# A change to a kernel

A Trainium2 kernel in raw Bass for eight cores. Each change is traced through the code before it is run; then its result is given, and at the end why.

## The inputs

From the reference program:

~~~python
kernel_name = 'mk_decoder_postln_d2_seqx_r8_7922b2'
~~~

The reference program's inputs, by name, type and shape, before any split over the cores:

~~~text
x: float32 [4, 256, 256]
itok_BxS_13_99985: int32 [4, 256]
ctx_2048: float32 [4, 256, 256]
pos_BxS2: int32 [4, 256]
itok_BxS_4096_4607: int32 [4, 256]
L0_attn_W_in: float32 [256, 1024]
L0_attn_conv_w: float32 [512, 1, 3]
L0_attn_conv_b: float32 [512]
L0_attn_W_x: float32 [512, 160]
L0_attn_W_dt: float32 [128, 512]
L0_attn_b_dt: float32 [512]
L0_attn_A_log: float32 [512, 16]
L0_attn_D: float32 [512]
L0_attn_W_out: float32 [512, 256]
L0_ffn_in_gamma: float32 [256]
L0_ffn_in_beta: float32 [256]
L0_ffn_agg_w: float32 [256, 256]
L0_ffn_agg_b: float32 [256]
L0_ffn_pn_gamma: float32 [256]
L0_ffn_pn_beta: float32 [256]
L0_ffn_d1_w: float32 [256, 1024]
L0_ffn_d1_b: float32 [1024]
L0_ffn_d2_w: float32 [1024, 256]
L0_ffn_d2_b: float32 [256]
L0_ffn_bc_w: float32 [256, 256]
L0_ffn_bc_b: float32 [256]
L0_ffn_gate_w: float32 [256, 256]
L0_ffn_gate_b: float32 [256]
L0_ffn_out_gamma: float32 [256]
L0_ffn_out_beta: float32 [256]
L1_attn_in_proj_w: float32 [10304, 256]
L1_attn_conv_w: float32 [6144, 1, 4]
L1_attn_conv_b: float32 [6144]
L1_attn_dt_bias: float32 [64]
L1_attn_A_log: float32 [64]
L1_attn_D: float32 [64]
L1_attn_norm_w: float32 [4096]
L1_attn_out_proj_w: float32 [256, 4096]
L1_xattn_Wq: float32 [2048, 256]
L1_xattn_Wk: float32 [512, 256]
L1_xattn_Wv: float32 [512, 256]
L1_xattn_Wo: float32 [256, 2048]
L1_xattn_q_norm_w: float32 [128]
L1_xattn_k_norm_w: float32 [128]
L1_ffn_router_weight: float32 [8, 256]
L1_ffn_gate_up_proj: float32 [8, 352, 256]
L1_ffn_down_proj: float32 [8, 256, 176]
L1_ffn_sh_gate_w: float32 [704, 256]
L1_ffn_sh_up_w: float32 [704, 256]
L1_ffn_sh_down_w: float32 [256, 704]
L1_ffn_shared_gate_w: float32 [1, 256]
~~~

## The kernel

This version passes the check below. Parts that the changes do not touch are left out, as marked.

~~~python
from contextlib import ExitStack
import numpy as np
import concourse.bass as bass
from concourse import mybir
F32 = mybir.dt.float32
F32R = mybir.dt.float32r
BF16 = mybir.dt.bfloat16
I32 = mybir.dt.int32
U32 = mybir.dt.uint32
ALU = mybir.AluOpType
ACT = mybir.ActivationFunctionType
AX = mybir.AxisListType
P = 128
CORES = 8
BATCH, SEQ, DM = 4, 256, 256
PAIR = CORES // BATCH
TOK = SEQ
# ... lines 18 to 23 stand in the diff
SI = SH * SP
QH, KVH, HD = 16, 4, 128
REP = QH // KVH
NE, IM, ISH = 8, 176, 704
FH = 1024
K_STEPS = 4
# ... lines 30 to 46 left out
class Link:
    def __init__(self, eng, sem):
        self.eng, self.sem, self.n = eng, sem, 0
    def mark(self, ins):
        self.n = self.n + 1
        return ins.then_inc(self.sem, 1)
    def wait(self, but=0):
        self.eng.wait_ge(self.sem, self.n - but)
    def __call__(self, ins):
        self.mark(ins)
        self.wait()
# ... lines 58 to 61 left out
def rsqrt_seed(v, link, out, half, sign=1):
    magic = 0x5F3759DF - (1 << 22) - (1 << 31 if sign < 0 else 0)
    link(v.tensor_scalar(out.bitcast(I32), half.bitcast(I32), -0.5, float(magic), ALU.mult, ALU.add))
def half_of(v, half, var, eps, scale=1.0):
    return v.tensor_scalar(half, var, 0.5 * scale, 0.5 * eps, ALU.mult, ALU.add)
def rsqrt_on_vector(v, link, out, var, tmp, eps, scale=1.0):
# ... lines 68 to 73 stand in the diff
    rsqrt_seed(v, link, out, half, sign=-1)
    for _ in range(NEWTON):
        for c in each:
            link.wait(but=n - 1)
            link.mark(v.scalar_tensor_tensor(out=part[:, c], in0=out[:, c], scalar=half[:, c], in1=out[:, c], op0=ALU.mult, op1=ALU.mult))
        for c in each:
            link.wait(but=n - 1)
            link.mark(v.scalar_tensor_tensor(out=out[:, c], in0=part[:, c], scalar=1.5, in1=out[:, c], op0=ALU.subtract, op1=ALU.mult))
    link.wait()
def rsqrt_wide(v, link, out, half, tmp):
    part, _ = tmp
# ... lines 85 to 87 left out
        link(v.scalar_tensor_tensor(out=part, in0=part, scalar=-1.0, in1=half, op0=ALU.mult, op1=ALU.mult))
        link(v.scalar_tensor_tensor(out=out, in0=part, scalar=1.5, in1=out, op0=ALU.add, op1=ALU.mult))
def rsqrt_through_psum(v, link, out, half, part):
    rsqrt_seed(v, link, out, half)
    for _ in range(NEWTON):
        link(v.scalar_tensor_tensor(out=part, in0=half, scalar=-1.0, in1=out, op0=ALU.mult, op1=ALU.mult))
        link(v.tensor_tensor(part, part, out, ALU.mult))
        link(v.scalar_tensor_tensor(out=out, in0=part, scalar=1.5, in1=out, op0=ALU.add, op1=ALU.mult))
# ... lines 96 to 107 left out
class Shared:
    def __init__(self, nc, ctx, out):
        sb = lambda name, shape, dt=F32: ctx.enter_context(nc.sbuf_tensor(name, shape, dt))
        self.nc, self.ctx, self.out = nc, ctx, out
        self.stored = self.sem("stored")
        self.all = Tokens(sb, "x", NT, parts=True)
        self.own = Tokens(sb, "own", 1, parts=False)
        self.ahead_loaded = {stage: self.sem(f"ahead_{stage}") for stage in Ahead.STAGES}
        self.half = sb("half", [P, PAIR])
# ... lines 117 to 125 left out
        self.half_ident_made = self.sem("half_ident_made")
        self.stats = sb("stats", [P, NT, 6])
# ... lines 128 to 134 stand in the diff
    def bring_in(self, act, function):
        act.activation(self.looked_at[:, self.looks:self.looks + 1], self.ones[:, 0:1], function)
        self.looks = self.looks + 1
# ... lines 138 to 140 left out
    def tmp(self, n, parts=P):
        return [self.rs_tmp[0:parts, k, 0:n] for k in range(2)]
class PostNorm:
    def __init__(self, sh, tag, x, banks, order=(0, 1)):
        self.sh, self.x, self.banks, self.order = sh, x, banks, order[0:x.n]
# ... lines 146 to 151 stand in the diff
    def add_up(self, v, link, t):
        tok, sh = self.x.tok, self.sh
# ... lines 154 to 160 stand in the diff
    def split(self, v):
        for t in range(self.x.n):
            part = (slice(None), slice(None), slice(t * P, (t + 1) * P))
# ... lines 164 to 167 left out
    def vector(self, v, add=None, one_by_one=False):
        sh, tok, n = self.sh, self.x.tok, self.x.n
        link = Link(v, self.link)
        if one_by_one:
            for t in self.order:
                self.add_up(v, link, t)
        else:
            for t in range(n):
                v.wait_ge(self.y_ready, t + 1)
                link.mark(add(t) if add else v.tensor_tensor(tok[:, t, :], tok[:, t, :], sh.psum[:, self.banks[t], 0:DM], ALU.add))
            for t in range(n):
# ... lines 179 to 188 stand in the diff
        pe.wait_ge(self.y_ready, self.x.n)
        self.sh.keep_clock(pe, spare, busy[0])
# ... lines 191 to 193 left out
    def turn(self, pe, t):
        pe.wait_ge(self.normed, self.order.index(t) + 1)
# ... lines 196 to 199 left out
    def wait_feat(self, eng):
        eng.wait_ge(self.x_feat_ready, self.x.n)
# ... lines 202 to 207 stand in the diff
        act.wait_ge(self.turned, self.order.index(t) + 1)
        act.activation(self.x.feat[:, :, t * P:(t + 1) * P],
                       self.sh.psum[:, self.banks[t], 0:DM].rearrange("p (c n) -> p c n", c=KC),
                       ACT.Copy).then_inc(self.x_feat_ready, 1)
# ... lines 212 to 223 left out
def stage_mamba(nc, sh, io):
    with ExitStack() as ctx:
        def sb(name, shape, dt=F32):
            return ctx.enter_context(nc.sbuf_tensor(name, shape, dt))
# ... lines 228 to 243 left out
        s = sh.sem
# ... lines 245 to 253 left out
            "dt_mm", "dt_positive", "abs_made", "log_done", "dt_ready", "dtu_ready"))
        b_loaded = [s(f"m_b_loaded{i}") for i in range(MS // PIECE)]
# ... lines 256 to 261 stand in the diff
        first_made, rest_made, second_made, third_made = (s("m_" + n) for n in (
            "first_made", "rest_made", "second_made", "third_made"))
        sh.kv_hi_made, ctx_hi_made, ctx_lo_made = (s("m_" + n) for n in ("kv_hi_made", "ctx_hi_made", "ctx_lo_made"))
# ... lines 265 to 267 left out
        norm = PostNorm(sh, "m", sh.all, banks=(0, 1))
        psum = sh.psum
# ... lines 270 to 323 left out
            sh.thought.load(sp, io)
        @block.gpsimd
# ... lines 326 to 331 stand in the diff
            def take_first(q):
                w, piece = piece_at(q)
# ... lines 334 to 337 left out
            def read_far_out(n):
# ... lines 339 to 342 left out
                else:
                    pool.wait_ge(summed, FAR[j - 1] + 1)
# ... lines 345 to 360 left out
        def split_late(pool):
            hi, lo = sh.attention.ctx_parts
            sh.experts.wait(pool)
# ... lines 364 to 370 left out
        sh.split_late = split_late
        @block.tensor
        def _(pe):
# ... lines 374 to 412 left out
            for n in range(MS):
# ... lines 414 to 416 left out
                for h, part in enumerate(HALVES):
# ... lines 418 to 426 left out
                    elif h == 1:
                        mm.then_inc(summed, 1)
# ... lines 429 to 438 left out
            for t in range(NT):
                for k in range(MC // 2, MC):
                    mm = output(k, t)
                mm.then_inc(norm.y_ready, 1)
# ... lines 443 to 448 left out
        def _(act):
# ... lines 450 to 452 left out
            def step(m, exists):
                if exists(0):
                    act.wait_ge(proj_done, m + 1)
                    act.activation(acc[:, m, :], psum[:, m, 0:TOK], ACT.Identity, bias=small[:, col["conv_b"]][:, m:m + 1],
                                   scale=small[:, col["conv_w"]][:, 3 * m + 1:3 * m + 2]).then_inc(acc_made, 1)
# ... lines 458 to 462 left out
            act.activation(flat_a, small[:, col["a_log"]], ACT.Exp).then_inc(a_ready, 1)
# ... lines 464 to 467 left out
            for h, part in enumerate(HALVES):
                for m in range(part.start, part.stop):
                    act.wait_ge(dt_mm, m + 1)
                    act.activation(soft[:, m, :], psum[:, m, 0:TOK], ACT.Abs,
                                   bias=small[:, col["b_dt"]][:, m:m + 1]).then_inc(abs_made, 1)
                act.wait_ge(abs_made, part.stop)
                act.activation(soft[:, part, :], soft[:, part, :], ACT.Exp, scale=-1.0).then_inc(ln_ready, 1)
            for h, part in enumerate(HALVES):
                act.wait_ge(ln_ready, h + 1)
                act.activation(soft[:, part, :], soft[:, part, :], ACT.Ln, bias=1.0).then_inc(log_done, 1)
# ... lines 478 to 485 left out
            for n in range(MS):
# ... lines 487 to 495 left out
                if n == 0:
                    sh.thought_up.wait(act)
                if n == SUMS_FROM:
                    sh.thought_down.wait(act)
# ... lines 500 to 509 left out
                act.activation(gate[:, part, :], gate[:, part, :], ACT.Silu).then_inc(gate_done, 1)
            for q in range(PARTED, 2 * PARTED):
# ... lines 512 to 517 stand in the diff
            link = Link(v, v_link)
            w = small[:, col["conv_w"]]
            v.wait_ge(small_loaded, 16)
# ... lines 521 to 527 left out
            sh.thought_small.wait(v)
# ... lines 529 to 551 left out
            flat = lambda tile, slot: tile[:, slot, :, :].rearrange("p m n -> p (m n)")
# ... lines 553 to 563 left out
            def read_out(n):
# ... lines 565 to 567 left out
                if k >= 2:
                    v.wait_ge(summed, near[k - 2] + 1)
                for tiles in [slice(0, MC)] if n < MS - 1 else HALVES:
                    shape = [P, tiles.stop - tiles.start, TOK]
                    v.tensor_tensor(read[:, k % 2, tiles, :], state[:, n % SLOTS, tiles, :],
                                    psum[:, C + k % 2, 0:TOK].unsqueeze(1).broadcast_to(shape), ALU.mult).then_inc(read_ready, 1)
# ... lines 574 to 586 left out
            v.tensor_scalar(th.d2_mean[:, :], th.d2_mean[:, :], 1.0 / DM, None, ALU.mult).then_inc(means_made, 1)
# ... lines 588 to 590 left out
        sh.came = norm
        return block
ROPE = HD // 2
KT = 2 * SEQ // P
NS = KT + REP
NTAB = KT + 1
# ... lines 597 to 602 left out
class Rope:
# ... lines 604 to 607 left out
    def scratch(self, sh, sb):
# ... lines 609 to 614 left out
        self.reduced, self.looked_up, self.minus_made, self.made, self.quarter_made, self.folded = (sh.sem("r_" + n) for n in (
            "reduced", "looked_up", "minus_made", "made", "quarter_made", "folded"))
    def angles(self, v, link):
        arg, pos_f = self.arg, self.pos_f
        shape = [P, NTAB, ROPE]
        self.group.wait(v)
# ... lines 621 to 632 left out
        link(v.scalar_tensor_tensor(out=rem[:, :, :], in0=self.cyc[:, :, :], scalar=-(PI_1, PI_2, PI_3)[part],
                                    in1=(rem if part else self.arg)[:, :, :], op0=ALU.mult, op1=ALU.add))
# ... lines 635 to 660 left out
class Ahead:
    STAGES = ("positions", "ids", "thought_small", "thought_up", "thought_down", "experts", "thought", "attention_split", "ssd_d", "ssd", "attention", "moe")
    def __init__(self, sh, stage, ctx, side=None):
        self.nc, self.ctx, self.side, self.loaded, self.loads = sh.nc, ctx, side, sh.ahead_loaded[stage], []
    def plain(self, name, shape, dt=F32):
        return self.ctx.enter_context(self.nc.sbuf_tensor(name, shape, dt, side=self.side))
    def tile(self, source, shape, spread=False, dt=F32):
# ... lines 668 to 675 left out
    def wait(self, eng):
        eng.wait_ge(self.loaded, 16 * len(self.loads))
# ... lines 678 to 707 left out
    sh.thought_small = Ahead(sh, "thought_small", ctx, side="right")
# ... lines 709 to 713 left out
    sh.ctx_feat, sh.ctx_own = w.tile("ctx_feat", [P, KC, BATCH, SEQ]), w.tile("ctx_own", [P, KC, SEQ])
# ... lines 715 to 724 left out
    late.ctx_val, late.ms = late.plain("a_ctx_val", [P, KVH, NT, HD]), late.plain("a_ms", [P, KVH, NS])
# ... lines 726 to 739 left out
    w.agg_w, w.bc_w, w.gate_w = (w.tile("f_" + n, [P, KC, DM]) for n in ("agg_w", "bc_w", "gate_w"))
# ... lines 741 to 749 left out
class Triple:
    def __init__(self, group, name, raw, k, n):
        self.n = k * n
        flat = lambda t: t[:, :, :].rearrange("p k n -> p (k n)")
        tiles = [group.plain(f"{name}_part{i}", [P, k, n], BF16) for i in range(3)]
        self.rest = flat(raw)
        self.tiles, self.parts = tiles, [flat(t) for t in tiles]
# ... lines 757 to 779 left out
def stage_token_experts(nc, sh, io):
    FC = SEQ // P
    sh.attention_late = ahead_attention(sh, sh.ctx)
    sh.half_ident = sh.ctx.enter_context(nc.sbuf_tensor("half_ident", [P, PAIR, P], F32))
    sh.ssd_ctx = ExitStack()
    sh.ssd = ahead_ssd(sh, sh.ssd_ctx)
    with ExitStack() as ctx:
        def sb(name, shape, dt=F32):
            return ctx.enter_context(nc.sbuf_tensor(name, shape, dt))
# ... lines 789 to 792 left out
        s = sh.sem
        own_ready, v_link = s("e_own_ready"), s("e_v_link")
        came = sh.came
# ... lines 796 to 798 left out
        norm = PostNorm(sh, "e", sh.all, banks=(6, 7), order=(1, 0))
        psum, ctxw = sh.psum, sh.ctx_feat
        steps = [(e, f) for e in range(NEX) for f in range(FC)]
        BANKS, BIAS = 5, th.BIAS
        block = Programs()
        @block.sync
        def _(sp):
            came.wait_feat(sp)
# ... lines 807 to 809 left out
        def _(pool):
            came.wait_feat(pool)
            sh.rope.quarter_turn(pool)
            ssd_constants(pool, sh.ssd, tri, const)
            shape = [P, PAIR, P]
            pool.tensor_tensor(sh.half_ident[:, :, :], sh.ident[:, :].unsqueeze(1).broadcast_to(shape),
                               sh.half[:, :].unsqueeze(2).broadcast_to(shape), ALU.mult).then_inc(sh.half_ident_made, 1)
# ... lines 817 to 819 left out
        def _(pe):
            sh.experts.wait(pe)
# ... lines 822 to 829 left out
            for t in norm.order:
                for j in range(NEX * FC):
                    if t == norm.order[0]:
                        pe.wait_ge(hid_done, j + 1)
                    mm = pe.matmul(psum[:, 6 + t, 0:DM], hid[:, j, t * P:(t + 1) * P], ctxw[:, j % FC, j // FC, :],
                                   start=j == 0, stop=j == NEX * FC - 1)
                mm.then_inc(norm.y_ready, 1)
            norm.turn(pe, norm.order[0])
        @block.scalar
        def _(act):
            for j in range(len(steps)):
# ... lines 841 to 847 stand in the diff
            rope = sh.rope
            wide = lambda e: mask[:, e, :].unsqueeze(1).broadcast_to([P, KC, TOK])
            came.wait_feat(v)
# ... lines 851 to 863 left out
            total = psum[:, BIAS, 3 * FH // P:3 * FH // P + 1]
            link.mark(v.scalar_tensor_tensor(out=th.d2_bias[:, :], in0=total.broadcast_to([P, KC]), scalar=-1.0 / DM,
                                             in1=th.small[:, th.col["d2_b"]], op0=ALU.mult, op1=ALU.add))
            link.mark(v.tensor_scalar(th.d2_bias_mean[:, :], total, 1.0 / DM, None, ALU.mult))
            link(v.tensor_reduce(th.d1_bias[:, :], triples(psum, BIAS, FH // P), AX.X, ALU.add))
# ... lines 869 to 875 stand in the diff
        return block
def stage_thought(nc, sh, io):
    HC = FH // P
    with sh.thought_ctx as ctx:
        def sb(name, shape, dt=F32):
            return ctx.enter_context(nc.sbuf_tensor(name, shape, dt))
        a, x, came = sh.thought, sh.all, sh.came
# ... lines 883 to 885 left out
        cen, sq, u, biased = (sb("f_" + n, [P, KC]) for n in ("cen", "sq", "u", "biased"))
        last_and_beta = sb("f_last_and_beta", [P, KC, 2])
        u_rest, u_parts = sb("f_u_rest", [P, KC]), sb("f_u_parts", [P, KC, 3], BF16)
        sq_sum, thought_sum, mean, dot = (sb("f_" + n, [P, 1]) for n in ("sq_sum", "thought_sum", "mean", "dot"))
        two_rs = sb("f_rs", [P, 2])
        rs, other_rs = two_rs[:, 0:1], two_rs[:, 1:2]
        agg_bias, down = sb("f_agg_bias", [P, KC]), sb("f_down", [P, KC])
        pre, hid, hid_rest, dots = (sb("f_" + n, [P, HC]) for n in ("pre", "hid", "hid_rest", "dots"))
        hid_parts = sb("f_hid_parts", [P, HC, 3], BF16)
        s = sh.sem
        v_link = s("f_v_link")
        u_ready, sq_ready, thought_summed, pre_ready, hid_ready, dot_ready, thought_ready = (s("f_" + n) for n in (
# ... lines 898 to 903 stand in the diff
        norm = PostNorm(sh, "f", x, banks=(0, 1))
        psum = sh.psum
        last = x.feat[:, :, SEQ - 1]
        SUM, UP, DOWN, MEAN, GATE, BC, X_BETA = 0, 1, 2, 3, 4, 5, 7
        total, step_mean = psum[:, SUM, 0:1], psum[:, MEAN, 0:1]
# ... lines 909 to 911 left out
        def _(pe):
# ... lines 913 to 928 left out
            a.wait(pe)
            pe.wait_ge(came.x_feat_ready, 1)
            sums(total, last).then_inc(summed, 1)
            pe.wait_ge(sq_ready, 1)
            sums(total, sq_sum[:, :]).then_inc(summed, 1)
# ... lines 934 to 940 left out
            sums(total, thought_sum[:, :]).then_inc(summed, 1)
            came.turn(pe, came.order[1])
            for i in range(K_STEPS):
                pe.wait_ge(sq_ready, i + 2)
                sums(total, sq_sum[:, :]).then_inc(summed, 1)
                pe.wait_ge(u_ready, i + 2)
                column_product(pe, triples(psum, UP, HC), a.d1, u_parts, HC, KC).then_inc(up_mm, 1)
                if i == 0:
                    came.wait_feat(pe)
# ... lines 950 to 957 left out
            for k in range(KC):
                mm = pe.matmul(psum[:, BC, 0:DM], thought[:, k:k + 1].broadcast_to([P, P]), a.bc_w[:, k, :],
                               start=False, stop=k == KC - 1, skip_group_check=True)
            mm.then_inc(bc_mm, 1)
            for part in range(2 * NT):
                add_beta(part)
# ... lines 964 to 977 stand in the diff
            link = Link(v, v_link)
            vec = lambda name: small[:, col[name]]
            minus_mean = lambda out, src: v.scalar_tensor_tensor(out=out, in0=total.broadcast_to([P, KC]), scalar=-1.0 / DM,
                                                                 in1=src, op0=ALU.mult, op1=ALU.add)
            def squares():
                v.scalar_tensor_tensor(out=sq[:, :], in0=cen[:, :], scalar=1.0, in1=cen[:, :], op0=ALU.mult, op1=ALU.mult,
# ... lines 984 to 990 stand in the diff
            link(minus_mean(cen[:, :], last))
# ... lines 992 to 1003 stand in the diff
                                   op0=ALU.mult, op1=ALU.add, accum_out=thought_sum[:, :]).then_inc(thought_summed, 1)
            came.normalise(v, other, other_rs)
            v.wait_ge(summed, 3)
            link.mark(v.tensor_scalar(mean[:, :], total, 1.0 / DM, None, ALU.mult))
            link(minus_mean(cen[:, :], thought[:, :]))
            for i in range(K_STEPS):
# ... lines 1010 to 1035 left out
            for t in range(NT):
                link.mark(v.tensor_tensor(mixed[:, t, :], gate[:, t, :], psum[:, BC, 0:DM], ALU.mult))
            for t in range(NT):
                link.wait(but=1)
                link.mark(v.tensor_tensor(mixed[:, t, :], mixed[:, t, :], x.tok[:, t, :], ALU.add))
            for t in range(NT):
# ... lines 1042 to 1054 stand in the diff
            norm.vector(v, add=lambda t: v.scalar_tensor_tensor(out=x.tok[:, t, :], in0=mixed[:, t, :], scalar=sh.rstd[:, t:t + 1],
                                                                in1=psum[:, X_BETA, t * DM:(t + 1) * DM], op0=ALU.mult, op1=ALU.add))
        sh.came = norm
# ... lines 1058 to 1066 left out
def read_kv(act, sh, bank, sq, first, g, val, done):
# ... lines 1068 to 1070 left out
    act.activation(val[:, g, :, :], kv_tiles(sh, bank)[:, :, HD:2 * HD], ACT.Copy).then_inc(done, 1)
class ContextKV:
    BANK = 0
    def __init__(self, sh, scratch):
        self.sh, self.sq = sh, scratch.rearrange("p (g t n) -> p g t n", g=KVH, t=NT)
        self.mm, self.read = sh.sem("a_ctx_mm"), sh.sem("a_ctx_read")
# ... lines 1077 to 1084 left out
QUAD = P // CS
# ... lines 1086 to 1097 left out
RING_IN, RING_OUT = 2, 3
# ... lines 1099 to 1120 left out
def stage_ssd(nc, sh, io):
    with sh.ssd_ctx as ctx:
        def sb(name, shape, dt=F32):
            return ctx.enter_context(nc.sbuf_tensor(name, shape, dt))
# ... lines 1125 to 1140 left out
        rs = sb("s_rs", [P, NT])
        cum_eye = sb("s_cum_eye", [P, BATCH_ROUNDS, NT, HR, CS])
        cum_dram = nc.dram_tensor("s_cum_dram", [NBATCH, NT, QUAD, CS * HB], F32, kind="Internal").ap()
        s = sh.sem
# ... lines 1145 to 1161 left out
        norm = PostNorm(sh, "h", x, banks=(4, 5))
        context = sh.context = ContextKV(sh, cum_rows[:, 0].rearrange("p t n h -> p (t n h)"))
        psum = sh.psum
        X0, Z, HT, Y0, OUT, BC = 0, 2, 3, 4, 6, 7
        bank = lambda b: psum[:, b, :].rearrange("p (a n) -> p a n", a=2)
        flat = lambda ap: ap.rearrange("p a n -> p (a n)")
# ... lines 1168 to 1189 left out
        def _(sp):
            def load_in(i, which):
                if i >= NPAIR:
                    return
                q, last = i % RING_IN, i - RING_IN
# ... lines 1195 to 1239 left out
        def _(pe):
# ... lines 1241 to 1335 left out
            def step(i, exists):
# ... lines 1337 to 1362 left out
            k.wait(pe)
# ... lines 1364 to 1372 left out
        def _(act):
            link = Link(act, a_link)
            def last_tap(dst, b, rows, done):
                for f, row in enumerate(rows):
                    w = k.conv[:, row, :]
                    act.activation(dst[:, f, :], bank(b)[:, f, :], ACT.Identity, bias=w[:, SK:SK + 1],
                                   scale=w[:, SK - 1:SK]).then_inc(done, 1)
# ... lines 1380 to 1389 left out
            def bc_silu(r):
                act.wait_ge(bc_conv, r + 1)
                act.activation(flat(bc[:, r % 2]), flat(bc[:, r % 2]), ACT.Silu).then_inc(bc_done, 1)
            def exponentials(first, count):
                act.wait_ge(seg_done, first + count)
                slots = seg[:, first % BATCH_ROUNDS:first % BATCH_ROUNDS + count].rearrange("p r a t h n -> p (r a t h n)")
                act.activation(slots, slots, ACT.Exp).then_inc(exp_done, count)
# ... lines 1397 to 1403 left out
            def step(i, exists):
# ... lines 1405 to 1408 left out
                if exists(1):
# ... lines 1410 to 1412 left out
                    act.activation(flat(hid[:, (i - 1) % 2]), psum[:, HT, :], ACT.Copy).then_inc(hid_done, 1)
# ... lines 1414 to 1417 left out
                    for f in range(2):
                        act.activation(w_out[:, q, f, :], w_out[:, q, f, :], ACT.Copy,
                                       scale=k.norm_w[:, 2 * (i - 1) + f:2 * (i - 1) + f + 1]).then_inc(w_scaled, 1)
                if exists(2):
                    act.wait_ge(yg_done, i - 1)
                    if i >= 4:
# ... lines 1424 to 1430 stand in the diff
                            exponentials(r, 1)
                    act.wait_ge(conv, i + 1)
                    act.activation(flat(acc[:, i % 2]), flat(acc[:, i % 2]), ACT.Silu).then_inc(u_done, 1)
# ... lines 1434 to 1436 left out
                    act.activation(flat(gate[:, i % 2]), psum[:, Z, :], ACT.Silu).then_inc(gate_done, 1)
# ... lines 1438 to 1445 left out
            k.wait(act)
# ... lines 1447 to 1449 left out
            act.activation(dt_f[:, :], psum[0:SH, BC, 0:TOK], ACT.Identity, bias=k.head[:, 0:1]).then_inc(dt_biased, 1)
# ... lines 1451 to 1453 left out
            act.activation(a_f[:, :], a_f[:, :], ACT.Ln, bias=1.0).then_inc(log_done, 1)
# ... lines 1455 to 1467 left out
        def _(pool):
            link = Link(pool, p_link)
            def spread_d(c):
                part = slice(c * SH // QUAD, (c + 1) * SH // QUAD)
                shape = [P, SH // QUAD, CS]
                pool.tensor_tensor(k.d_eye[:, part, :], k.d[:, part].unsqueeze(2).broadcast_to(shape),
                                   k.eye_c[:, :].unsqueeze(1).broadcast_to(shape), ALU.mult).then_inc(d_spread, 1)
# ... lines 1475 to 1500 left out
            def step(i, exists):
# ... lines 1502 to 1517 left out
            k.first.wait(pool)
# ... lines 1519 to 1534 left out
        def _(v):
            link = Link(v, v_link)
            def convolve(dst, b, rows, done):
                for back in range(1, SK):
                    for f, row in enumerate(rows):
                        if back > 1:
                            link.wait(but=1)
                        ins = v.scalar_tensor_tensor(out=dst[:, f, back:SEQ], in0=bank(b)[:, f, 0:SEQ - back],
# ... lines 1543 to 1581 left out
            def step(i, exists):
                b, q = divmod(i, SB)
                if exists(2):
# ... lines 1585 to 1589 left out
                    v.tensor_tensor(flat(yg[:, i % 2]), psum[:, Y0 + i % 2, :], flat(gate[:, i % 2]), ALU.mult).then_inc(yg_done, 1)
# ... lines 1591 to 1606 left out
            k.wait(v)
# ... lines 1608 to 1626 left out
            v.sem_inc(norm.y_ready, NT)
            norm.vector(v, add=lambda t: v.scalar_tensor_tensor(
                out=x.tok[:, t, :], in0=bank(OUT)[:, t, :], scalar=rs[:, t:t + 1], in1=x.tok[:, t, :], op0=ALU.mult, op1=ALU.add))
        sh.came = norm
        return block
def stage_attention(nc, sh, io):
    sh.moe = ahead_moe(sh, sh.ctx)
    with ExitStack() as ctx:
        def sb(name, shape, dt=F32):
            return ctx.enter_context(nc.sbuf_tensor(name, shape, dt))
# ... lines 1637 to 1639 left out
        NORMS = (0, 1), (1, 2), (2, KVH)
# ... lines 1641 to 1643 left out
        ms, rs = sh.attention_late.ms, sb("a_rs", [P, KVH, NS])
# ... lines 1645 to 1648 left out
        neg_max, bias, total, inv = (sb("a_" + n, [P, 2]) for n in ("neg_max", "bias", "total", "inv"))
# ... lines 1650 to 1652 left out
        s = sh.sem
        (own_mm, own_ready, x_mm, q_mm, kt_mm, qt_mm, s_mm, p_mm, pv_mm, wo_mm) = (s("a_" + n) for n in (
            "own_mm", "own_ready", "x_mm", "q_mm", "kt_mm", "qt_mm", "s_mm", "p_mm", "pv_mm", "wo_mm"))
        (x_read, q_read, k_hi, q_hi, exp_done, p_turned, attn_read) = (s("a_" + n) for n in (
# ... lines 1657 to 1663 stand in the diff
        norm, came = PostNorm(sh, "a", own, banks=(OUT,)), sh.came
        q_bank = lambda g: psum[:, Q + g % 2, :]
        values_of = lambda g, t: sh.attention_late.ctx_val[:, g, t, :] if t < NT else val[:, g, t - NT, :]
        FIRST, LAST = -2, QH + 2
# ... lines 1668 to 1672 left out
        def _(sp):
            came.wait_feat(sp)
            sh.moe.load(sp, io)
        @block.gpsimd
        def _(pool):
            def add_keys(g):
                pool.wait_ge(ctx_parts_done, g + 1)
                pool.wait_ge(k_parts, g + 1)
                pool.tensor_tensor(k_rot[:, g], k_rot[:, g], k_t2[:, g], ALU.add).then_inc(k_sum, 1)
            def add_queries(g):
                pool.wait_ge(q_parts, g + 1)
                pool.tensor_tensor(q_rot[:, g], q_rot[:, g], q_t2[:, g % 2], ALU.add).then_inc(q_rot_done, 1)
            def norm_keys(g, b):
                pool.wait_ge(k_sum, g + 1)
                pool.wait_ge(factors_done, b + 1)
                flat = k_rot[:, g].rearrange("p t a n -> p t (a n)")
                pool.tensor_tensor(flat, flat, rs[:, g, 0:KT].unsqueeze(2).broadcast_to([P, KT, HD]), ALU.mult).then_inc(k_rot_done, 1)
# ... lines 1690 to 1700 left out
        def _(pe):
# ... lines 1702 to 1711 left out
            def turn_queries(g):
                pe.wait_ge(q_rot_done, g + 1)
# ... lines 1714 to 1720 left out
            def turn_keys(g):
                pe.wait_ge(k_rot_done, g + 1)
# ... lines 1723 to 1753 left out
            def output(n):
# ... lines 1755 to 1758 left out
                mm.then_inc(wo_mm if n < QH - 1 else norm.y_ready, 1)
            def turn_own():
                pe.wait_ge(came.normed, NT)
# ... lines 1762 to 1769 left out
            sh.attention_late.wait(pe)
            came.wait_feat(pe)
            came.wait_parts(pe)
# ... lines 1773 to 1794 left out
        def _(act):
            def read_x(g):
                act.wait_ge(x_mm, g + 1)
                if g >= 1:
                    act.wait_ge(x_read, g)
                read_kv(act, sh, X + g % 2, sq, NT, g, val, x_read)
            def read_q(g):
                act.wait_ge(q_mm, g + 1)
                if g >= 1:
                    act.wait_ge(q_read, g)
                for h in range(REP):
# ... lines 1806 to 1811 stand in the diff
            def first_part_q(g):
                act.wait_ge(qt_mm, g + 1)
                act.activation(q_f[0][:, g, :, :].rearrange("p h n -> p (h n)"), psum[:, Q_TURN, :], ACT.Copy).then_inc(q_hi, 1)
            def exps(n, g, h):
# ... lines 1816 to 1818 left out
                act.activation(prob[:, n % 2, :], psum[:, SCORE + n % 2, :], ACT.Exp, bias=bias[:, n % 2:n % 2 + 1],
                               scale=q_scale[:, g, h:h + 1], accum_out=total[:, n % 2:n % 2 + 1]).then_inc(exp_done, 1)
# ... lines 1821 to 1825 left out
            def scale_probs(n):
                act.wait_ge(inv_done, n + 1)
                act.activation(prob[:, n % 2, :], prob[:, n % 2, :], ACT.Copy, scale=inv[:, n % 2:n % 2 + 1]).then_inc(scaled, 1)
# ... lines 1829 to 1836 left out
            for g in range(KVH):
                if g == KVH - 1:
                    first_part_q(0)
# ... lines 1840 to 1845 stand in the diff
                if 0 <= n - 1 < QH:
                    attended(n - 1)
                if 0 <= n < QH:
                    probs_turned(n)
                if 0 <= n + 1 < QH:
                    scale_probs(n + 1)
# ... lines 1852 to 1858 stand in the diff
            def take_own():
                link(v.tensor_scalar(own.tok[:, 0, :], x.tok[:, 0, :], sh.half[:, 0:1], None, ALU.mult))
                link(v.scalar_tensor_tensor(out=own.tok[:, 0, :], in0=x.tok[:, 1, :], scalar=sh.half[:, 1:2],
                                            in1=own.tok[:, 0, :], op0=ALU.mult, op1=ALU.add))
            def rotate(rot, t2, src, cos, sin, done):
                src = src.rearrange("p t (a n) -> p t a n", a=2)
                link.mark(v.tensor_tensor(rot, src, cos, ALU.mult))
# ... lines 1866 to 1872 left out
            def rotate_x(g):
                v.wait_ge(x_read, g + 1)
                rotate_keys(g, X + g % 2, slice(NT, KT), k_parts)
            def rotate_q(g):
                v.wait_ge(q_read, g + 1)
                if g >= 2:
                    v.wait_ge(q_rot_done, g - 1)
# ... lines 1880 to 1882 left out
            def factors(b):
                first, end = NORMS[b]
# ... lines 1885 to 1895 stand in the diff
                rsqrt_wide(v, link, flat(rs), flat(ms), sh.tmp((end - first) * NS))
                v.tensor_scalar(q_scale[:, g, :], rs[:, g, KT:NS], HD ** -0.5, None, ALU.mult).then_inc(factors_done, 1)
# ... lines 1898 to 1904 left out
            def maxima(n, g, h):
# ... lines 1906 to 1912 left out
                v.tensor_tensor(bias[:, p], neg_max[:, p], q_scale[:, g, h:h + 1], ALU.mult).then_inc(bias_done, 1)
            def invert_total(n):
# ... lines 1915 to 1918 left out
                v.reciprocal(inv[:, p], total[:, p]).then_inc(inv_done, 1)
# ... lines 1920 to 1945 left out
        sh.came = norm
        return block
NSH = ISH // IM
NV = NE + NSH
IC = 2
IP = IM // IC
def stage_moe(nc, sh, io):
    with ExitStack() as ctx:
        def sb(name, shape, dt=F32):
            return ctx.enter_context(nc.sbuf_tensor(name, shape, dt))
# ... lines 1956 to 1958 left out
        neg_max, total = sb("x_neg_max", [P, 1]), sb("x_total", [P, 1])
# ... lines 1960 to 1965 left out
        s = sh.sem
# ... lines 1967 to 1973 left out
        GU, TURN, OUT, ROUTE = 0, RING, RING + 2, RING + 3
        norm, came = PostNorm(sh, "x", x, banks=(OUT,)), sh.came
        psum = sh.psum
        block = Programs()
        @block.sync
        def _(sp):
            sp.wait_ge(norm.normed, 1)
# ... lines 1981 to 1983 left out
        def _(pool):
            came.wait_feat(pool)
# ... lines 1986 to 1989 left out
        def _(pe):
            sh.moe.wait(pe)
            came.wait_feat(pe)
# ... lines 1993 to 1995 left out
            def step(e, exists):
# ... lines 1997 to 2021 left out
        def _(act):
            act.wait_ge(shifted_done, 1)
            act.activation(shifted[:, :], shifted[:, :], ACT.Exp).then_inc(r_act, 1)
            act.wait_ge(turned_over, 1)
            act.activation(share[:, NE:NV], minus_gate[:, 0:1].broadcast_to([P, NSH]), ACT.Exp).then_inc(r_act, 1)
            sh.bring_in(act, ACT.Silu)
            def step(e, exists):
# ... lines 2029 to 2033 left out
                if exists(1):
                    act.wait_ge(ht_mm, e)
                    if exists(3):
# ... lines 2037 to 2043 stand in the diff
            v.wait_ge(r_mm, 1)
            v.tensor_copy(logit[:, :], psum[:, ROUTE, 0:NE + 1]).then_inc(logit_ready, 1)
# ... lines 2046 to 2065 left out
            v.reciprocal(share[:, NE:NV], share[:, NE:NV]).then_inc(shared_done, 1)
# ... lines 2067 to 2074 left out
            v.wait_ge(dn_mm, NV)
            v.sem_inc(norm.y_ready, 1)
# ... lines 2077 to 2080 left out
    before = nc.snapshot_sems()
    sh.came = None
# ... lines 2083 to 2108 left out
        sh = Shared(nc, ctx, out)
# ... lines 2110 to 2113 left out
def lay_out(i):
# ... lines 2115 to 2133 left out
    tiles = lambda a, n: a.T.reshape(KC, P, -1, n).transpose(2, 1, 0, 3)
# ... lines 2135 to 2158 left out
def lay_out_core(i, core):
    b, half = divmod(core, PAIR)
# ... lines 2161 to 2182 left out
~~~

## The check

Each version is built for the chip and then run in the instruction-level simulator with its race detector on. The run must end, and the outputs must be finite and agree with the reference within bounds. A version can fail by a data race, a semaphore race, a deadlock, NaN or inf, wrong values, a read of memory that it has not written, or a refusal by the build. The simulator fills memory that was never written with NaN and refuses most reads of bytes that still belong to an earlier tile. The race detector takes semaphore waits and drains, with what follows from them, as order. Queue order serves between TensorE's matmuls and transposes, except in the row-tile case below; on another engine it does not order a compute instruction's write after an earlier compute instruction's read, whatever the distance. It also counts as data races, when nothing orders them, two engines on one PSUM bank and 32-partition quadrant, reads included; two matmuls from different row tiles of one tiling mode into one bank and quadrant; and two Pool instructions in which different Q7 cores both read or both write the same 16 partitions, the cores being counted from each operand's start partition. A wait on an engine's compute instruction covers its earlier compute instructions. Most reads of SBUF or PSUM bytes last written under another tensor's name are refused, padding included.

## Change 1, to the kernel above

~~~diff
--- before.py
+++ after.py
@@ -18,6 +18,7 @@
 NT = TOK // P
 KC = DM // P
 LN_EPS = 1e-5
+FF_EPS = 1e-6
 MI, MS, MR = 512, 16, 128
 MC = MI // P
 SH, SP, SG, SK, CS = 64, 64, 8, 4, 32
@@ -68,6 +69,19 @@
     half, part = tmp
     link(half_of(v, half, var, eps, scale))
     rsqrt_of_half(v, link, out, half, part)
+ROOT = ACT.Abs_reciprocal_sqrt
+def minus_half_of(v, out, var, eps, scale=1.0):
+    return v.tensor_scalar(out, var, -0.5 * scale, -0.5 * eps, ALU.mult, ALU.add)
+def refine(v, link, root, minus_half, part):
+    n = root.shape[-1]
+    each = [slice(j, j + 1) for j in range(n)]
+    link.wait()
+    for c in each:
+        link.mark(v.scalar_tensor_tensor(out=part[:, c], in0=root[:, c], scalar=minus_half[:, c], in1=root[:, c], op0=ALU.mult, op1=ALU.mult))
+    for c in each:
+        link.wait(but=n - 1)
+        link.mark(v.scalar_tensor_tensor(out=root[:, c], in0=part[:, c], scalar=1.5, in1=root[:, c], op0=ALU.add, op1=ALU.mult))
+    link.wait()
 def rsqrt_of_half(v, link, out, half, part):
     n = out.shape[-1]
     each = [slice(j, j + 1) for j in range(n)]
@@ -128,7 +142,8 @@
         self.mean_var = sb("mean_var", [P, NT, 2])
         self.rstd = sb("rstd", [P, NT])
         self.rs_tmp = sb("rs_tmp", [P, 2, 16])
-        self.looked_at, self.looks = sb("looked_at", [P, 16]), 0
+        self.looked_at, self.looks = sb("looked_at", [P, 48]), 0
+        self.eps = sb("eps", [P, 2])
         self.psum = ctx.enter_context(nc.psum_tensor("psum", [P, 8, 512], F32))
     def sem(self, name):
         return self.nc.alloc_semaphore(name=name)
@@ -146,6 +161,7 @@
         self.y_ready = sh.sem(f"{tag}_y_ready")
         self.link = sh.sem(f"{tag}_norm_link")
         self.normed = sh.sem(f"{tag}_normed")
+        self.var_ready, self.rooted = sh.sem(f"{tag}_var_ready"), sh.sem(f"{tag}_rooted")
         self.turned = sh.sem(f"{tag}_turned")
         self.x_feat_ready = sh.sem(f"{tag}_x_feat")
         self.hi_ready, self.lo_ready = sh.sem(f"{tag}_x_hi"), sh.sem(f"{tag}_x_lo")
@@ -154,7 +170,12 @@
         v.wait_ge(self.y_ready, self.order.index(t) + 1)
         link(v.tensor_tensor(tok[:, t, :], tok[:, t, :], sh.psum[:, self.banks[t], 0:DM], ALU.add))
         link(v.bn_stats(sh.stats[:, t, :], tok[:, t, :]))
-        link(v.bn_aggr(sh.mean_var[:, t, :], sh.stats[:, t, :]))
+        v.bn_aggr(sh.mean_var[:, t, :], sh.stats[:, t, :]).then_inc(self.var_ready, 1)
+    def prepare(self, act):
+        self.sh.bring_in(act, ROOT)
+    def root(self, act, tiles, ready):
+        act.wait_ge(self.var_ready, ready)
+        act.activation(self.sh.rstd[:, tiles], self.sh.mean_var[:, tiles, 1], ROOT, bias=self.sh.eps[:, 0:1]).then_inc(self.rooted, 1)
     def normalise(self, v, t, rstd):
         tok = self.x.tok
         v.tensor_scalar(tok[:, t, :], tok[:, t, :], self.sh.mean_var[:, t, 0:1], rstd, ALU.subtract, ALU.mult).then_inc(self.normed, 1)
@@ -179,10 +200,13 @@
                 link.wait(but=n - 1)
                 link.mark(v.bn_stats(sh.stats[:, t, :], tok[:, t, :]))
             for t in range(n):
-                link.wait(but=n - 1)
-                link.mark(v.bn_aggr(sh.mean_var[:, t, :], sh.stats[:, t, :]))
-            link.wait()
-        rsqrt_on_vector(v, link, sh.rstd[:, 0:n], sh.mean_var[:, 0:n, 1], sh.tmp(n), LN_EPS)
+                link.wait(but=n - 1 - t)
+                v.bn_aggr(sh.mean_var[:, t, :], sh.stats[:, t, :]).then_inc(self.var_ready, 1)
+        v.wait_ge(self.var_ready, n)
+        minus_half, part = sh.tmp(n)
+        link.mark(minus_half_of(v, minus_half, sh.mean_var[:, 0:n, 1], LN_EPS))
+        v.wait_ge(self.rooted, 1)
+        refine(v, link, sh.rstd[:, 0:n], minus_half, part)
         for t in range(n):
             self.normalise(v, t, sh.rstd[:, t:t + 1])
     def tensor(self, pe, busy=(0, 0), spare=None):
@@ -202,6 +226,7 @@
     def wait_parts(self, eng):
         eng.wait_ge(self.lo_ready, self.x.n)
     def scalar(self, act):
+        self.root(act, slice(0, self.x.n), self.x.n)
         for t in range(self.x.n):
             self.take(act, t)
     def take(self, act, t):
@@ -256,6 +281,7 @@
         decay_ready, drive_ready, scan_done, read_ready, summed = (s("m_" + n) for n in (
             "decay_ready", "drive_ready", "scan_done", "read_ready", "summed"))
         y_gated, v_link = s("m_y_gated"), s("m_v_link")
+        eps_made = s("m_eps_made")
         resets_made, z_kept, c_mm = s("m_resets_made"), s("m_z_kept"), s("m_c_mm")
         c_far_loaded, far_ready = s("m_c_far_loaded"), s("m_far_ready")
         near = [n for n in range(MS) if n not in FAR]
@@ -326,6 +352,8 @@
         def _(pool):
             pool.memset(sh.ones[:, :], 1.0).then_inc(const_made, 1)
             pool.memset(sh.ident[:, :], 0.0).then_inc(const_made, 1)
+            pool.memset(sh.eps[:, 0:1], LN_EPS).then_inc(eps_made, 1)
+            pool.memset(sh.eps[:, 1:2], FF_EPS).then_inc(eps_made, 1)
             pool.wait_ge(const_made, 2)
             pool.affine_select(out=sh.ident[:, :], in_=sh.ident[:, :], compare_op=ALU.not_equal, fill=1.0,
                                base=0, pattern=[[-1, P]], channel_multiplier=1).then_inc(const_made, 1)
@@ -512,6 +540,8 @@
                 make_second(q)
             sh.attention.wait(act)
             act.activation(kv_hi, w_kv, ACT.Copy).then_inc(sh.kv_hi_made, 1)
+            norm.prepare(act)
+            act.wait_ge(eps_made, 2)
             norm.scalar(act)
         @block.vector
         def _(v):
@@ -841,7 +871,10 @@
                 act.wait_ge(pre_done, j + 1)
                 act.activation(hid[:, j, :], psum[:, j % BANKS, 0:TOK], ACT.Silu).then_inc(silu_done, 1)
             sh.rope.look_up(act)
-            norm.take(act, norm.order[0])
+            norm.prepare(act)
+            last = norm.order[0]
+            norm.root(act, slice(last, last + 1), 1)
+            norm.take(act, last)
         @block.vector
         def _(v):
             link, n_link = Link(v, v_link), Link(v, norm.link)
@@ -869,7 +902,11 @@
             link(v.tensor_tensor(th.d1_bias[:, :], th.d1_bias[:, :], th.small[:, th.col["d1_b"]], ALU.add))
             last = norm.order[0]
             norm.add_up(v, n_link, last)
-            rsqrt_on_vector(v, n_link, sh.rstd[:, last:last + 1], sh.mean_var[:, last, 1:2], sh.tmp(1), LN_EPS)
+            v.wait_ge(norm.var_ready, 1)
+            minus_half, part = sh.tmp(1)
+            n_link.mark(minus_half_of(v, minus_half, sh.mean_var[:, last, 1:2], LN_EPS))
+            v.wait_ge(norm.rooted, 1)
+            refine(v, n_link, sh.rstd[:, last:last + 1], minus_half, part)
             norm.normalise(v, last, sh.rstd[:, last:last + 1])
             norm.add_up(v, n_link, norm.order[1])
         sh.came = norm
@@ -898,6 +935,8 @@
             "u_ready", "sq_ready", "thought_summed", "pre_ready", "hid_ready", "dot_ready", "thought_ready"))
         summed, means_mm, up_mm, down_mm, gate_mm, bc_mm = (s("f_" + n) for n in (
             "summed", "means_mm", "up_mm", "down_mm", "gate_mm", "bc_mm"))
+        half_made, rooted, out_var, out_rooted = (s("f_" + n) for n in ("half_made", "step_rooted", "out_var", "out_rooted"))
+        minus_half, step = sh.tmp(2)
         gelu_done, gate_ready, beta_added, kv_lo_made = (s("f_" + n) for n in ("gelu_done", "gate_ready", "beta_added", "kv_lo_made"))
         w_kv, kv_hi, kv_lo = (w[:, :, :, :].rearrange("p c g n -> p (c g n)") for w in [sh.attention.kv] + sh.attention.kv_parts)
         cut = KC * KVH * 2 * HD // K_STEPS
@@ -964,14 +1003,23 @@
             norm.tensor(pe)
         @block.scalar
         def _(act):
-            sh.bring_in(act, ACT.Gelu)
+            act.wait_ge(half_made, 2)
+            act.activation(two_rs[:, :], minus_half[:, 0:2], ROOT, scale=-2.0).then_inc(rooted, 1)
             came.take(act, came.order[1])
             for i in range(K_STEPS):
+                act.wait_ge(half_made, i + 3)
+                act.activation(rs, minus_half[:, 0:1], ROOT, scale=-2.0).then_inc(rooted, 1)
+                sh.bring_in(act, ACT.Gelu)
                 act.wait_ge(pre_ready, i + 1)
                 act.activation(hid[:, :], pre[:, :], ACT.Gelu).then_inc(gelu_done, 1)
                 act.activation(hid_parts[:, :, 0], pre[:, :], ACT.Gelu).then_inc(gelu_done, 1)
+                if i < K_STEPS - 1:
+                    sh.bring_in(act, ROOT)
             act.wait_ge(gate_mm, NT)
             act.activation(gate[:, :, :].rearrange("p t n -> p (t n)"), psum[:, GATE, :], ACT.Sigmoid).then_inc(gate_ready, 1)
+            norm.prepare(act)
+            act.wait_ge(out_var, NT)
+            act.activation(sh.rstd[:, :], sh.mean_var[:, :, 1], ROOT, bias=sh.eps[:, 1:2]).then_inc(out_rooted, 1)
             norm.scalar(act)
         @block.vector
         def _(v):
@@ -984,7 +1032,9 @@
                                        accum_out=sq_sum[:, :]).then_inc(sq_ready, 1)
             def norm_factor(n):
                 v.wait_ge(summed, n)
-                rsqrt_on_vector(v, link, rs, total, sh.tmp(1), 1e-6, scale=1.0 / DM)
+                minus_half_of(v, minus_half[:, 0:1], total, FF_EPS, 1.0 / DM).then_inc(half_made, 1)
+                v.wait_ge(rooted, n - 2)
+                refine(v, link, rs, minus_half[:, 0:1], step[:, 0:1])
             v.wait_ge(sh.rope.made, 8)
             v.wait_ge(sh.kv_hi_made, 1)
             v.wait_ge(summed, 1)
@@ -992,12 +1042,13 @@
             squares()
             v.tensor_tensor(last_and_beta[:, :, 0], cen[:, :], vec("in_g"), ALU.mult)
             v.tensor_copy(last_and_beta[:, :, 1], vec("in_b")).then_inc(u_ready, 1)
-            half, part = sh.tmp(2)
             other = came.order[1]
-            link.mark(half_of(v, half[:, 1:2], sh.mean_var[:, other, 1:2], LN_EPS))
+            v.wait_ge(came.var_ready, 2)
+            minus_half_of(v, minus_half[:, 1:2], sh.mean_var[:, other, 1:2], LN_EPS).then_inc(half_made, 1)
             v.wait_ge(summed, 2)
-            link(half_of(v, half[:, 0:1], total, 1e-6, 1.0 / DM))
-            rsqrt_of_half(v, link, two_rs[:, :], half, part)
+            minus_half_of(v, minus_half[:, 0:1], total, FF_EPS, 1.0 / DM).then_inc(half_made, 1)
+            v.wait_ge(rooted, 1)
+            refine(v, link, two_rs[:, :], minus_half, step)
             v.wait_ge(up_mm, 1)
             link(v.tensor_tensor(agg_bias[:, :], agg[:, :, 1], vec("agg_b"), ALU.add))
             v.scalar_tensor_tensor(out=thought[:, :], in0=agg[:, :, 0], scalar=rs, in1=agg_bias[:, :],
@@ -1042,13 +1093,15 @@
                 link.wait(but=1)
                 link.mark(v.bn_stats(sh.stats[:, t, :], mixed[:, t, :]))
             for t in range(NT):
-                link.wait(but=1)
-                link.mark(v.bn_aggr(sh.mean_var[:, t, :], sh.stats[:, t, :]))
+                link.wait(but=NT - 1 - t)
+                v.bn_aggr(sh.mean_var[:, t, :], sh.stats[:, t, :]).then_inc(out_var, 1)
             for t in range(NT):
-                link.wait(but=1)
+                v.wait_ge(out_var, t + 1)
                 link.mark(v.scalar_tensor_tensor(out=mixed[:, t, :], in0=mixed[:, t, :], scalar=sh.mean_var[:, t, 0:1],
                                                  in1=a.out_g[:, :], op0=ALU.subtract, op1=ALU.mult))
-            rsqrt_on_vector(v, link, sh.rstd[:, :], sh.mean_var[:, :, 1], sh.tmp(NT), 1e-6)
+            link.mark(minus_half_of(v, minus_half, sh.mean_var[:, :, 1], FF_EPS))
+            v.wait_ge(out_rooted, 1)
+            refine(v, link, sh.rstd[:, :], minus_half, step)
             v.wait_ge(beta_added, NT)
             v.wait_ge(kv_lo_made, K_STEPS)
             v.sem_inc(norm.y_ready, NT)
@@ -1424,7 +1477,7 @@
                         act.wait_ge(sq_added, i - 2)
                     act.activation(flat(sq[:, i % 2]), flat(yg[:, i % 2]), ACT.Square).then_inc(sq_done, 1)
                 if i == NPAIR:
-                    sh.bring_in(act, ACT.Exp)
+                    norm.prepare(act)
                 if exists(0):
                     if i == 0:
                         for r in range(BATCH_ROUNDS):
@@ -1657,7 +1710,7 @@
             "x_read", "q_read", "k_hi", "q_hi", "exp_done", "p_turned", "attn_read"))
         (ctx_parts_done, k_parts, q_parts, factors_done, k_split, q_split, bias_done, scaled, v_link) = (s("a_" + n) for n in (
             "ctx_parts_done", "k_parts", "q_parts", "factors_done", "k_split", "q_split", "bias_done", "scaled", "v_link"))
-        k_sum, k_rot_done, q_rot_done, inv_done = (s("a_" + n) for n in ("k_sum", "k_rot_done", "q_rot_done", "inv_done"))
+        k_sum, k_rot_done, q_rot_done, inv_done, rooted = (s("a_" + n) for n in ("k_sum", "k_rot_done", "q_rot_done", "inv_done", "kq_rooted"))
         psum = sh.psum
         CTX, X, Q, OWN = ContextKV.BANK, 4, 6, 7
         SCORE, K_TURN, Q_TURN, TURN, OUT, PV = 0, 2, 3, 4, 5, 6
@@ -1806,6 +1859,10 @@
                     ins = act.activation(sq[:, NT + h, :], q_bank(g)[:, h * P:(h + 1) * P], ACT.Square,
                                          accum_out=ms[:, g, KT + h:KT + h + 1])
                 ins.then_inc(q_read, 1)
+            def root(g):
+                act.wait_ge(x_read, g + 1)
+                act.wait_ge(q_read, g + 1)
+                act.activation(rs[:, g, :], ms[:, g, :], ROOT, bias=sh.eps[:, 1:2], scale=1.0 / HD).then_inc(rooted, 1)
             def first_part_k(g):
                 act.wait_ge(kt_mm, g + 1)
                 act.activation(k_f[0][:, g, :], psum[:, K_TURN, :], ACT.Copy).then_inc(k_hi, 1)
@@ -1840,6 +1897,11 @@
                     first_part_k(0)
                 read_x(g)
                 read_q(g)
+                if g < 2:
+                    root(g)
+                if g == 1:
+                    sh.bring_in(act, ACT.Exp)
+            norm_prepared = LAST - 3
             for n in range(FIRST, LAST):
                 if 0 <= n + 1 < QH:
                     exps(n + 1, (n + 1) // REP, (n + 1) % REP)
@@ -1852,7 +1914,10 @@
                 for g in later(n, 4):
                     first_part_k(g)
                     first_part_q(g)
+                if n == norm_prepared:
+                    norm.prepare(act)
             norm.scalar(act)
+            sh.bring_in(act, ACT.Exp)
         @block.vector
         def _(v):
             link = Link(v, v_link)
@@ -1885,11 +1950,13 @@
                 g = slice(first, end)
                 flat = lambda t: t[:, g, :].rearrange("p g n -> p (g n)")
                 if end <= 2:
-                    half, part = (psum[:, SCORE + 1, k * NS:(k + 1) * NS] for k in range(2))
-                    link.wait()
+                    minus_half, part = (psum[:, SCORE + 1, k * NS:(k + 1) * NS] for k in range(2))
                     v.wait_ge(ctx_parts_done, KVH)
-                    link(v.tensor_scalar(half, flat(ms), 0.5 / HD, 0.5e-6, ALU.mult, ALU.add))
-                    rsqrt_through_psum(v, link, flat(rs), half, part)
+                    link(minus_half_of(v, minus_half, flat(ms), FF_EPS, 1.0 / HD))
+                    v.wait_ge(rooted, end)
+                    link(v.tensor_tensor(part, minus_half, flat(rs), ALU.mult))
+                    link(v.tensor_tensor(part, part, flat(rs), ALU.mult))
+                    link(v.scalar_tensor_tensor(out=flat(rs), in0=part, scalar=1.5, in1=flat(rs), op0=ALU.add, op1=ALU.mult))
                     v.tensor_scalar(q_scale[:, first, :], rs[:, first, KT:NS], HD ** -0.5, None, ALU.mult).then_inc(factors_done, 1)
                     return
                 link(v.tensor_scalar(flat(ms), flat(ms), 0.5 / HD, 0.5e-6, ALU.mult, ALU.add))
@@ -2037,7 +2104,10 @@
                         act.wait_ge(dn_mm, e - 2)
                     act.activation(hid_f[:, (e - 1) % 2, :, :].rearrange("p c n -> p (c n)"), psum[0:IP, TURN + (e - 1) % 2, 0:IC * P],
                                    ACT.Copy).then_inc(ht_read, 1)
+                if e == NV - 1:
+                    norm.prepare(act)
             pipeline(NV, step, 1)
+            norm.root(act, slice(0, 1), 1)
         @block.vector
         def _(v):
             link = Link(v, v_link)
~~~

### Trace

Step 1, hunks in diff order.
- `FF_EPS = 1e-6`: a constant.
- `ROOT`, `minus_half_of`, `refine`: a ScalarE root plus one Newton step on VectorE.
- `looked_at` grows 16→48 columns; `eps` is `[P, 2]` (+136 bytes per partition).
- `PostNorm`: semaphores `var_ready`, `rooted`; `add_up` ends in `var_ready`; `prepare`, `root`.
- `vector()`: waits `but=n - 1 - t`, then `rooted`, then `refine`. `scalar()` calls `root` first.
- Mamba: two Pool memsets with `eps_made`; ScalarE prepares and waits.
- Experts: `root` for tile `order[0]`; VectorE refines.
- Thought: `half_made`, `step_rooted`, `out_var`, `out_rooted`; `minus_half, step = sh.tmp(2)`.
- SSD: `bring_in(Exp)` becomes `norm.prepare`.
- Attention: `kq_rooted`, `root(g)` for g < 2, `factors` on PSUM bank 1.
- MoE: prepare at `NV - 1`, then `root(slice(0, 1), 1)`.

Step 2, arithmetic of `refine`. The input is m = -0.5(v+eps). `part` = r·m·r, then r = (part + 1.5)·r, the positive Newton form. For n = 2 the first loop marks two, and the second waits `but=1`, where column 0's part is the mark before the last. After column 0's update is marked, the next `but=1` includes column 1's part. The final `link.wait()` finishes all. For n = 1, `but=0`. The opening `link.wait()` covers the marked `minus_half_of`. Values are sound.

Step 3, `vector()` counts. With n = 2: two add marks, two `bn_stats` marks, link 4. `bn_aggr` t=0 waits 3 (stats 0 done), t=1 waits 4. The aggregate no longer marks, so a fixed `but` would have been wrong for t=1; `n - 1 - t` closes that. With n = 1, the wait is the full count. `v.wait_ge(self.var_ready, n)` replaces the removed `link.wait()` before `mean_var` is read. In the one-by-one form, `add_up` no longer waits for its aggregate, but the same line does.

Step 4, can ScalarE overwrite `sh.rstd` while an earlier stage's `normalise` reads it? `root` waits `var_ready`, incremented by a VectorE `bn_aggr` later in its queue than those reads, and a wait covers earlier instructions of that engine. Conversely, `mean_var` is read by ScalarE; the next aggregate into those columns follows `v.wait_ge(self.rooted, 1)`. Both directions are ordered.

Step 5, mamba. The Pool writes `eps` columns 0 and 1; `act.wait_ge(eps_made, 2)` precedes `root`, and later stages run on the same ScalarE queue behind that wait. The added memsets do not increment `const_made`, so `pool.wait_ge(const_made, 2)` keeps its meaning. `norm.prepare(act)` stands before the `eps_made` wait and reads `sh.ones`, the first Pool memset. Is this ordered? The ScalarE lines that would carry `const_made` are left out (450-452, 487-495). It comes at the end of ScalarE's program, after all its waits on the scan, so an inherited order is likely but not printed.

Step 6, experts. `order=(1, 0)`, last = 1. `add_up` of tile 1 brings `var_ready` to 1; `root(slice(1, 2), 1)` writes `rstd[:, 1:2]`, `rooted` = 1; VectorE waits both. `take(last)` then waits `turned` 1, which PE's `norm.turn(pe, norm.order[0])` supplies after `normed`. `root` comes before `take`, so there is no cycle. Tile 0's aggregate makes `var_ready` 2, with no wait here; does anything read it unordered? In thought, `v.wait_ge(came.var_ready, 2)` stands before that read.

Step 7, thought start. VectorE writes `minus_half` column 1 (`half_made` 1) and column 0 (2). ScalarE waits 2 and computes the root of -2·m = v+eps for both columns, `rooted` 1. VectorE waits 1, then `refine(two_rs, minus_half, step)`. Visibility of `minus_half` to VectorE itself follows from `half_made` to `rooted`. `other_rs` then feeds `came.normalise`, which raises `normed` for PE's `came.turn` and then `came.take`. No wait runs backwards.

Step 8, thought loop. PE raises `summed` three times before the loop (`last`, first `sq_sum`, `thought_sum`), then once per printed trip: 4 at i=0, 5, 6, 7 at i=3. Lines 950-957 and the `norm_factor` call are left out. With n = i+4, `v.wait_ge(rooted, n - 2)` asks 2, 3, 4, 5; ScalarE delivers i+2 = 2..5. `half_made` goes to i+3 = 3..6, matching `act.wait_ge(half_made, i + 3)`. Does ScalarE overwrite `rs` while VectorE uses the last trip's? The awaited `minus_half_of` lies behind those uses. Does VectorE overwrite `minus_half[:, 0:1]` while ScalarE reads? It had waited the preceding `rooted`. Its own reads ended with `refine`'s last wait.

Step 9, thought end. Stats marks: aggregate t=0 waits `but=1`, t=1 `but=0`; `out_var` 1, 2. The subtraction waits `out_var` t+1. ScalarE waits 2 and writes both `rstd` columns; VectorE waits `out_rooted`. `refine`'s opening wait also covers both `mixed` marks. `norm.scalar` later rewrites `rstd` only after the new `var_ready` 2, behind the `add` reads of `rstd`. The `mean_var` rewrite follows `out_rooted`. Ordered.

Step 10, attention. `root(0)` waits `x_read` 1 and `q_read` 1; these instructions follow the sums into `ms`, and ScalarE's earlier ones are covered. `factors`: b=0 waits `rooted` 1, b=1 waits 2; group (2, 4) keeps the old path and `root` is not run for it. One doubt is the removed `link.wait()` before bank 1 is written: context rotations may have read that bank. `v.wait_ge(ctx_parts_done, KVH)` remains, and each later trip's bank 1 operations are themselves linked with waits. Operands: `part, minus_half, flat(rs)` has one PSUM input, as have the next two; the Trainium skill's PSUM page allows at most one tensor input from PSUM on VectorE. Outputs are fp32. ScalarE's root touches SBUF only, so it adds no bank conflict.

Step 11, tails. `LAST - 3` = 15 lies in -2..17; the last `exps` is at n=14. SSD at `NPAIR` has no `exists(0)`. Its `norm.scalar` call is left out; without it VectorE would hang on `rooted`. MoE has no `take` printed and gets `root` explicitly. `looks` stays far below 48.

Step 12, semaphores. Six norms add 12; eps 1, thought 4, attention 1: 18 more. The overview page of the Trainium skill gives 256 per core; the existing total cannot be formed from the printed lines, so exhaustion is a residual risk.

Step 13, weighing. No printed line shows a fault. The riskiest new access is ScalarE's repeated write of `rs`, closed by `act.wait_ge(half_made, i + 3)`. Left over are the semaphore total, the `sh.ones` order and the unseen callers. The forecast is a pass.

Verdict before the run: it passes the check (chance of passing: 77 in 100).

### Result

The version passed the check. It also gave the right result on a Trainium2 chip.

## Why change 1 passed

A near version failed with a data race:

~~~text
PsumBankConflict: PSUM bank conflict (core 0): Activation READ(psum) and the earlier DVE READ(psum) both use PSUM bank 0, partitions 0-31, and nothing orders them: the earlier instruction is DVE instruction #121 and engine Activation is only synchronized with DVE instructions through #117.
[cut]
~~~

From that version to this one (the hunks that bear on the fault; 2 others are left out):

~~~diff
--- before.py
+++ after.py
@@ -1003,13 +1004,10 @@
         @block.scalar
         def _(act):
-            other = came.order[1]
-            act.wait_ge(came.var_ready, 2)
-            act.activation(other_rs, sh.mean_var[:, other, 1:2], ROOT, bias=sh.eps[:, 0:1]).then_inc(rooted, 1)
-            act.wait_ge(summed, 2)
-            act.activation(rs, total, ROOT, bias=sh.eps[:, 1:2], scale=1.0 / DM).then_inc(rooted, 1)
-            came.take(act, other)
+            act.wait_ge(half_made, 2)
+            act.activation(two_rs[:, :], minus_half[:, 0:2], ROOT, scale=-2.0).then_inc(rooted, 1)
+            came.take(act, came.order[1])
             for i in range(K_STEPS):
-                act.wait_ge(summed, i + 4)
-                act.activation(rs, total, ROOT, bias=sh.eps[:, 1:2], scale=1.0 / DM).then_inc(rooted, 1)
+                act.wait_ge(half_made, i + 3)
+                act.activation(rs, minus_half[:, 0:1], ROOT, scale=-2.0).then_inc(rooted, 1)
                 sh.bring_in(act, ACT.Gelu)
                 act.wait_ge(pre_ready, i + 1)
@@ -1034,9 +1032,8 @@
                                        accum_out=sq_sum[:, :]).then_inc(sq_ready, 1)
             def norm_factor(n):
-                minus_half, part = sh.tmp(1)
                 v.wait_ge(summed, n)
-                link.mark(minus_half_of(v, minus_half, total, FF_EPS, 1.0 / DM))
-                v.wait_ge(rooted, n - 1)
-                refine(v, link, rs, minus_half, part)
+                minus_half_of(v, minus_half[:, 0:1], total, FF_EPS, 1.0 / DM).then_inc(half_made, 1)
+                v.wait_ge(rooted, n - 2)
+                refine(v, link, rs, minus_half[:, 0:1], step[:, 0:1])
             v.wait_ge(sh.rope.made, 8)
             v.wait_ge(sh.kv_hi_made, 1)
@@ -1046,12 +1043,11 @@
             v.tensor_tensor(last_and_beta[:, :, 0], cen[:, :], vec("in_g"), ALU.mult)
             v.tensor_copy(last_and_beta[:, :, 1], vec("in_b")).then_inc(u_ready, 1)
-            half, part = sh.tmp(2)
             other = came.order[1]
             v.wait_ge(came.var_ready, 2)
-            link.mark(minus_half_of(v, half[:, 1:2], sh.mean_var[:, other, 1:2], LN_EPS))
+            minus_half_of(v, minus_half[:, 1:2], sh.mean_var[:, other, 1:2], LN_EPS).then_inc(half_made, 1)
             v.wait_ge(summed, 2)
-            link.mark(minus_half_of(v, half[:, 0:1], total, FF_EPS, 1.0 / DM))
-            v.wait_ge(rooted, 2)
-            refine(v, link, two_rs[:, :], half, part)
+            minus_half_of(v, minus_half[:, 0:1], total, FF_EPS, 1.0 / DM).then_inc(half_made, 1)
+            v.wait_ge(rooted, 1)
+            refine(v, link, two_rs[:, :], minus_half, step)
             v.wait_ge(up_mm, 1)
             link(v.tensor_tensor(agg_bias[:, :], agg[:, :, 1], vec("agg_b"), ALU.add))
~~~

The rule is in the message and the Trainium skill's PSUM page: two engines on one PSUM bank and quadrant collide, even reading.

The place most easily broken is the step norm in `stage_thought`. `total` is `psum[:, SUM, 0:1]`, bank 0. VectorE reads it in `minus_half_of(v, minus_half[:, 0:1], total, ...)`.

In the near version ScalarE read it too, by `act.activation(rs, total, ROOT, ...)`, after `act.wait_ge(summed, 2)`, and in the loop after `summed` of `i + 4`. VectorE waited for the same PE count, so both reads were released together. The message names ScalarE's read of bank 0 against DVE #121, with order only through #117. Likely #121 is that `minus_half_of` and #117 the `squares()` whose `sq_ready` PE awaited; three VectorE compute instructions stand between them in the code, which fits the two numbers.

In this version ScalarE reads SBUF: `act.activation(two_rs[:, :], minus_half[:, 0:2], ROOT, scale=-2.0)` after `act.wait_ge(half_made, 2)`, and in the loop after `half_made` of `i + 3`. VectorE alone reads `total` for the factor. The `scale=-2.0` turns -0.5(v+eps) back into v+eps. VectorE's wait for `rooted` precedes its next write of `minus_half`.

The trace in hindsight. Steps 7 and 8 decided it: the `half_made` and `rooted` counts recount to 3..6 and 2..5. 

The trace reached the real risk only in part. It saw that the root takes `minus_half`, but never asked whether two engines read bank 0. Step 10 asks about bank conflicts only in attention, and step 13 names the rewrite of `rs` as riskiest.

Steps 5, 8, 10 and 11 rest partly on left-out lines. "`looks` stays far below 48" is a guess: the printed calls make 16 in one pass over the stages, and the number of passes is not printed. The pass settles the doubts about the semaphore total, the `sh.ones` order and the unseen `norm.scalar` and `norm_factor` callers for the simulator; the chip run gave the right result.

To carry over. When work on a PSUM value moves to or is shared with a second engine, check that the two engines' reads of that bank and quadrant are ordered with each other; a common wait on the TensorE producer does not order them.
